# A change to a kernel

A Trainium2 kernel in raw Bass. Each change is traced through the code before it is run; then its result is given, and at the end why.

## The inputs

The reference program's inputs, by name, type and shape:

~~~text
x: float32 [2, 1024, 256]
cond_1024: float32 [2, 256]
L0_cond_Wx: float32 [256, 1024]
L0_cond_Wh: float32 [256, 1024]
L0_cond_b: float32 [1024]
L1_cond_W_router: float32 [8, 512]
L1_cond_router_bias: float32 [8]
L1_cond_s_w1: float32 [2, 512, 256]
L1_cond_s_w3: float32 [2, 512, 256]
L1_cond_s_w2: float32 [2, 256, 512]
L1_cond_r_w1: float32 [8, 256, 256]
L1_cond_r_w2: float32 [8, 256, 256]
~~~

## The kernel

This version passes the check below. Parts that the changes do not touch are left out, as marked.

~~~python
from contextlib import ExitStack
import numpy as np
import concourse.bass as bass
from concourse import mybir
ALU = mybir.AluOpType
ACT = mybir.ActivationFunctionType
F32 = mybir.dt.float32
F16 = mybir.dt.float16
U32 = mybir.dt.uint32
AX = mybir.AxisListType
RMAX = bass.bass_isa.ReduceOp.max
P = 128
B, T, D = 2, 1024, 256
KC = D // P
H4 = 4 * D
MC = H4 // P
HC = KC * B
GATES = MC * B
G, I, F, O = range(4)
PARTS = 3
LOW_COPIES, HIGH_COPIES = 12, 7
APART = 16
BESIDE = 384
LO = 2.0 ** 12
NTOK = B * T
BANK = 512
TS = 64
TT = TS * B
NT = T // TS
HS = 8
PIECES = TS // HS
NE = 8
FSH = 1024
NQ = FSH // P
HR = 256
RC = HR // P
F_OF, G_OF, I_OF, O_OF, C_OF = 1, 2, 3, 4, 5
TF_OF, TO_OF, TC_OF = 1, 2, 3
LOGITS = 1
LT = 3
UP1 = {3 * q + 2: q for q in range(NQ)}
UP3 = {3 * q + 3: q for q in range(NQ)}
SILU = {3 * q + 3: q for q in range(NQ)}
TIMES = {3 * q + 4: q for q in range(NQ)}
DOWN_SH = {3 * q + 7 if q < NQ - 1 else 3 * q + 8: q for q in range(NQ)}
SPREAD = {26: 0, 34: 1, 43: 2, 48: 3}
ROUTED = (27, 30, 35, 39, 44, 49, 53, 57)
UP_R0 = {s: e for e, s in enumerate(ROUTED)}
UP_R1 = {s + 1: e for e, s in enumerate(ROUTED)}
GATE = {s + 2: e for e, s in enumerate(ROUTED)}
DOWN_R0 = {s + 2: e for e, s in enumerate(ROUTED[1:] + (ROUTED[-1] + 2,))}
DOWN_R1 = {s + 1: e for s, e in DOWN_R0.items()}
LAST = max(DOWN_R1)
MF = MC // 2
XW_FIRST = [(1, m) for m in range(MC)] + [(n, m) for n in range(2, NT) for m in range(MF)]
TERMS = ((0, 0), (0, 1), (1, 0))
PIECES_XW = [(m, c, j) for m in range(MF, MC) for c in range(KC) for j in range(len(TERMS))]
PER = KC * len(TERMS)
XW = {0: PIECES_XW[:PER], 4: PIECES_XW[PER:2 * PER]}
XW.update({5 + i: [p] for i, p in enumerate(PIECES_XW[2 * PER:])})
XW_END = {s: p[-1][0] for s, p in XW.items() if p[-1][1:] == (KC - 1, len(TERMS) - 1)}
XMAX_N = 256
NX, NW = KC * NTOK // XMAX_N, KC * H4 // XMAX_N
MAX_OF = NX + NW
SCALES = MAX_OF + 10
HI = {SCALES + 2 + i: i for i in range(NW)}
LO_OF = {SCALES + 3 + i: i for i in range(2 * NW)}
SPLIT_HI, SPLIT_LO = 60, (61, 63)
STAGE_AT = 6
EDGE = {0: 2, 1: 3, TS - 1: 3}
def cond_resid_kernel(nc, xT, condT, wx, wh, bT, wr, rb, sw1, sw3, sw2, rw1, rw2, eye, iota, outT):
    with ExitStack() as ctx:
        def sb(name, shape, dt=F32):
            return ctx.enter_context(nc.sbuf_tensor(name, shape, dt))
        def sem(name):
            return ctx.enter_context(nc.semaphore(name))
        def bank(name, n=1):
            return ctx.enter_context(nc.psum_tensor(name, [P, n * BANK], F32))
        gates = bank("gates", 4)
        up_sh, up_rt, acc_lg, xw_next = (bank(n) for n in ("up_sh", "up_rt", "acc_lg", "xw_next"))
        parts = [gates[:, q * BANK:q * BANK + HC * PARTS] for q in range(4)]
        gi_xw = gates.rearrange("p (q n) -> p q n", n=BANK)[:, G:F, 0:HC * PARTS].rearrange(
            "p q (c j) -> p q c j", j=PARTS)[:, :, :, PARTS - 1]
        f_xw, o_xw = (parts[q].rearrange("p (c j) -> p c j", j=PARTS)[:, :, PARTS - 1] for q in (F, O))
        def beside(q, n, at=BESIDE):
            return gates[:, q * BANK + at:q * BANK + at + n]
        g_sum, i_sum, f_sum = (beside(q, HC * PARTS) for q in (G, I, F))
        fac = beside(I, HC * 3, BESIDE + 32).rearrange("p (c j) -> p c j", j=3)
        tf, o_sum = beside(F, HC, BESIDE + 32), beside(F, HC * PARTS, BESIDE + 64)
        cs = beside(O, HC * 3).rearrange("p (c j) -> p c j", j=3)
        tc = beside(O, HC, BESIDE + 32)
        xw_first = [xw_next[:, 0:TT], up_rt[:, 0:TT]]
        a1, a3 = up_sh[:, 0:TT], up_rt[:, 0:TT]
        acc = acc_lg[:, 0:KC * TT]
        logits = acc_lg[:, KC * TT:KC * TT + NE]
        gb_ps = [up_sh[:, j * TT:(j + 1) * TT] for j in range(4)]
        x_sb = sb("x_sb", [P, KC, NTOK + 2 * TT])
        xw = sb("xw", [P, (T + TS) * GATES])
        cond_sb = sb("cond_sb", [P, HC])
        wx_sb = sb("wx_sb", [P, KC, H4])
        wh_sb = sb("wh_sb", [P, KC, H4])
        wh_hi = sb("wh_hi", [P, KC, H4], F16)
        wh_lo = sb("wh_lo", [P, KC, H4], F16)
        wx_part = [sb("wx_hi", [P, KC, H4], F16), sb("wx_lo", [P, KC, H4], F16)]
        x_part = [sb("x_hi", [P, KC, TT], F16), sb("x_lo", [P, KC, TT], F16)]
        b_sb = sb("b_sb", [P, MC])
        b_twice = sb("b_twice", [P, KC])
        wr_sb = sb("wr_sb", [P, 2 * KC, NE])
        rb_sb = sb("rb_sb", [P, NE])
        sw1_sb = sb("sw1_sb", [P, KC, FSH])
        sw3_sb = sb("sw3_sb", [P, KC, FSH])
        sw2_sb = sb("sw2_sb", [P, NQ, D])
        rw1_sb = sb("rw1_sb", [P, KC, NE * HR])
        rw2_sb = sb("rw2_sb", [P, NE * RC, D])
        eye_sb = sb("eye_sb", [P, P])
        iota_sb = sb("iota_sb", [P, NE])
        wmax = sb("wmax", [P, 3])
        wtop = sb("wtop", [P, 3])
        scale = sb("scale", [P, 4, 3])
        tops, s_wh, s_wx, s_xin = scale[:, 0, :], scale[:, 3, 0:1], scale[:, 3, 1:2], scale[:, 3, 2:3]
        sc = sb("sc", [P, 6])
        unit, one_unit, half_lo, s_wh_lo, wh_g, wh_g_lo = (sc[:, j:j + 1] for j in range(6))
# ... lines 123 to 128 left out
        h_lo, h_hi = hh[:, :, 0, :], hh[:, :, 1, :]
        h32 = sb("h32", [P, 2, HS, HC])
        seeds = sb("seeds", [P, 2, HS, GATES])
# ... lines 132 to 134 left out
        to = sb("to", [P, HC])
        to1 = sb("to1", [P, HC])
        tpart = sb("tpart", [P, NE])
        cexp = sb("cexp", [P, KC, TT])
        h_part = sb("h_part", [P, 2, KC, HS * B])
        x_new = sb("x_new", [P, KC, TT])
        xt = sb("xt", [P, KC, TT])
        rt = sb("rt", [P, 10, NE])
        m8 = sb("m8", [P, 8])
        i8 = sb("i8", [P, 8], U32)
        if8 = sb("if8", [P, 8])
        den = sb("den", [P, 6])
        gfull = sb("gfull", [P, NE])
        th = sb("th", [P, TT])
        uu = sb("uu", [P, 2, TT])
        hid_sh = sb("hid_sh", [P, 2, TT])
        ge = sb("ge", [P, RC, TT])
        hid_rt = sb("hid_rt", [P, 2, RC, TT])
        osb = sb("osb", [P, KC, TT])
        s_lw, s_xw0, s_x = sem("wh_loaded"), sem("wx_loaded"), sem("x_loaded")
        s_in, s_mw = sem("router_loaded"), sem("moe_weights_loaded")
        s_scale, s_hi, s_lo = sem("scales_ready"), sem("weights_hi_ready"), sem("weights_lo_ready")
        s_xmax, s_wxs = sem("x_looked_over"), sem("wx_scale_ready")
        s_parts, s_xpart = sem("next_x_hi_ready"), sem("next_x_in_parts")
        s_link, s_own = sem("vector_setup_step"), sem("vector_step_done")
        s_setup = sem("vector_setup_done")
        s_top = sem("max_over_partitions")
        s_xwp0, s_xwc0 = sem("first_xw_product"), sem("first_xw_copied")
        s_hhi, s_hlo = sem("h_hi_ready"), sem("h_lo_ready")
        s_mul, s_sum, s_tanh = sem("f_g_i_o_multiplied"), sem("f_g_i_o_c_summed"), sem("f_o_c_tanh")
        s_scan, s_seeded = sem("scan_operands_ready"), sem("f_o_seeds_in_place")
        s_piece, s_staged, s_added = sem("piece_of_steps_done"), sem("piece_staged"), sem("h_added_to_x")
        s_xt = sem("tile_copied")
        s_xwp, s_xwe = sem("xw_product"), sem("xw_copied")
        s_cond = sem("cond_spread")
        s_lg, s_lc, s_lt = sem("logits"), sem("logits_clamped"), sem("logits_tanh")
        s_chain = sem("vector_router_step")
        s_gate = sem("gates_ready")
        s_up, s_up3, s_act = sem("up_for_scalar"), sem("up_w3_done"), sem("activated")
        s_hs, s_hr = sem("shared_hidden_step"), sem("routed_hidden_ready")
        s_dn = sem("mixture_summed")
        s_fin, s_st, s_free = sem("tile_finished"), sem("tile_stored"), sem("output_buffer_free")
        def wx_slice(w, i, n):
            w = w[:].rearrange("p k g -> p (k g)")
            return w[:, i * KC * H4 // n:(i + 1) * KC * H4 // n]
        def take_back(eng, s, n):
            eng.wait_ge(s, n)
            eng.sem_inc(s, -n)
        block = ctx.enter_context(nc.Block())
        @block.sync
        def _(sp):
            for dst, src in ((wh_sb[:], wh), (cond_sb[:], condT)):
                sp.dma_start(dst, src).then_inc(s_lw, 16)
            for dst, src in ((x_sb[:, :, 0:TT], xT[:, :, 0:TT]), (wx_sb[:], wx), (b_sb[:], bT)):
                sp.dma_start(dst, src).then_inc(s_xw0, 16)
            for dst, src in ((wr_sb[:], wr), (rb_sb[:], rb), (iota_sb[:], iota), (eye_sb[:], eye)):
                sp.dma_start(dst, src).then_inc(s_in, 16)
            sp.dma_start(x_sb[:, :, TT:NTOK], xT[:, :, TT:NTOK]).then_inc(s_x, 16)
            for dst, src in ((sw1_sb, sw1), (sw3_sb, sw3), (sw2_sb, sw2), (rw1_sb, rw1), (rw2_sb, rw2)):
                sp.dma_start(dst[:], src).then_inc(s_mw, 16)
            for n in range(NT):
                sp.sem_inc(s_free, 1)
                take_back(sp, s_fin, 1)
                sp.dma_start(outT[:, :, n * TT:(n + 1) * TT], osb[:]).then_inc(s_st, 16)
                take_back(sp, s_st, 16)
        @block.gpsimd
        def _(pool):
            g = nc.gpsimd
            g.memset(x_sb[:, :, NTOK:NTOK + 2 * TT], 0.0).then_inc(s_added, 1)
            g.memset(xw[:, T * GATES:(T + TS) * GATES], 0.0).then_inc(s_added, 1)
            pool.wait_ge(s_setup, 1)
            g.partition_all_reduce(wtop[:, 0:1], wmax[:, 0:1], P, RMAX).then_inc(s_top, 1)
            pool.wait_ge(s_xwc0, MC + 1)
            take_back(pool, s_added, 2)
            def stage(q, first):
                g.tensor_copy(seeds[:, q % 2, :, :].rearrange("p s g -> p (s g)"), xw[:, first]).then_inc(s_staged, 1)
            stage(0, slice(GATES, (HS + 1) * GATES))
            def piece(q, tile):
                pool.wait_ge(s_piece, 2 * q + 1)
                first = tile * (TS * GATES) + ((q + 1) * HS + 1) * GATES
                stage(q + 1, slice(first, first + HS * GATES))
                pool.wait_ge(s_piece, 2 * q + 2)
                g.tensor_tensor(h_part[:, q % 2].rearrange("p k (s b) -> p k s b", b=B),
                                h32[:, q % 2, :, :].rearrange("p s (k b) -> p k s b", b=B),
                                half_lo.rearrange("p (k s b) -> p k s b", k=1, s=1).broadcast_to([P, KC, HS, B]),
                                ALU.mult).then_inc(s_added, 1)
                pool.wait_ge(s_added, 2 * q + 1)
                g.tensor_tensor(x_new[:, :, q * HS * B:(q + 1) * HS * B], h_part[:, q % 2],
                                x_sb[:, :, tile * TT + q * HS * B:tile * TT + (q + 1) * HS * B], ALU.add).then_inc(s_added, 1)
            def finish():
                pool.wait_ge(s_added, 2 * PIECES)
                g.tensor_copy(xt[:], x_new[:]).then_inc(s_xt, 1)
                take_back(pool, s_piece, 2 * PIECES)
                take_back(pool, s_added, 2 * PIECES)
            for q in range(PIECES):
                piece(q, 0)
                if q == MAX_OF // HS:
                    pool.wait_ge(s_setup, 3)
                    g.partition_all_reduce(wtop[:, 1:3], wmax[:, 1:3], P, RMAX).then_inc(s_top, 1)
            finish()
            for it in range(1, NT):
                for q in range(PIECES):
                    piece(q, it)
                finish()
        @block.scalar
        def _(act):
            activation = nc.scalar.activation
            nc.scalar.preload_act_table(ACT.Gelu)
            act.wait_ge(s_scale, 4)
            for dst, dst_lo, src, by, by_lo in ((wh_hi[:, :, 0:D], wh_times_lo[:, :, 0:D], wh_sb[:, :, 0:D], wh_g, wh_g_lo),
                                                (wh_hi[:, :, D:H4], wh_times_lo[:, :, D:H4], wh_sb[:, :, D:H4], s_wh, s_wh_lo)):
                activation(dst, src, ACT.Identity, scale=by)
                activation(dst_lo, src, ACT.Identity, scale=by_lo).then_inc(s_hi, 1)
            def last_of(sums):
                return sums.rearrange("p (c j) -> p c j", j=PARTS)[:, :, PARTS - 1]
            def lstm(s):
                act.wait_ge(s_sum, 5 * s + F_OF)
                activation(tf, last_of(f_sum), ACT.Tanh, scale=0.5).then_inc(s_tanh, 1)
                act.wait_ge(s_sum, 5 * s + G_OF)
                activation(addend[:, :, 0:2], last_of(g_sum).rearrange("p (c o) -> p c o", o=1).broadcast_to([P, HC, 2]),
                           ACT.Tanh, scale=0.5).then_inc(s_scan, 1)
                act.wait_ge(s_sum, 5 * s + I_OF)
                activation(fac[:, :, 1], last_of(i_sum), ACT.Tanh, scale=0.5).then_inc(s_scan, 1)
                act.wait_ge(s_sum, 5 * s + O_OF)
                activation(to[:], last_of(o_sum), ACT.Tanh, scale=0.5).then_inc(s_tanh, 1)
                act.wait_ge(s_sum, 5 * s + C_OF)
                activation(tc, cs[:, :, 2], ACT.Tanh, scale=0.5).then_inc(s_tanh, 1)
            def first_tile(s):
                if s < len(XW_FIRST):
                    n, m = XW_FIRST[s]
                    act.wait_ge(s_xwp, s + 1)
                    activation(xw[:, n * TS * GATES:(n + 1) * TS * GATES].rearrange("p (t g) -> p t g", g=GATES)[:, :, m * B:(m + 1) * B],
                               xw_first[s % 2].rearrange("p (t b) -> p t b", b=B), ACT.Identity,
                               bias=b_twice[:, m:m + 1] if m < KC else b_sb[:, m:m + 1], scale=2.0 if m < KC else 1.0).then_inc(s_xwe, 1)
                if s in HI:
                    if HI[s] == 0:
                        act.wait_ge(s_wxs, 1)
                    activation(wx_slice(wx_part[0], HI[s], NW), wx_slice(wx_sb, HI[s], NW), ACT.Identity, scale=s_wx).then_inc(s_hi, 1)
            def mixture(s, xw_at=None):
                if s == LT:
                    act.wait_ge(s_lc, 1)
                    activation(rt[:, 1, :], rt[:, 0, :], ACT.Tanh, scale=-1.0 / 64).then_inc(s_lt, 1)
                if s in UP1:
                    act.wait_ge(s_up, UP1[s] + 1)
                    activation(th[:], a1, ACT.Tanh, scale=0.5).then_inc(s_act, 1)
                if s in XW_END and xw_at is not None:
                    m = XW_END[s]
                    act.wait_ge(s_xwp, m - MF + 1)
                    activation(xw_at[:, :, m * B:(m + 1) * B], xw_next[:, 0:TT].rearrange("p (t b) -> p t b", b=B), ACT.Identity,
                               bias=b_sb[:, m:m + 1], scale=xw_scale[:, 0:1]).then_inc(s_xwe, 1)
                if s in UP_R1:
                    act.wait_ge(s_up, NQ + UP_R1[s] + 1)
                    activation(ge[:], up_rt[:, 0:RC * TT].rearrange("p (c t) -> p c t", c=RC), ACT.Gelu).then_inc(s_act, 1)
            def split_hi(tile):
                activation(x_part[0][:], x_sb[:, :, (tile + 2) * TT:(tile + 3) * TT], ACT.Identity, scale=s_xin).then_inc(s_parts, 1)
            for s in range(TS):
                lstm(s)
# ... lines 292 to 295 left out
            take_back(act, s_xwp, len(XW_FIRST))
            for it in range(1, NT):
                xw_at = xw[:, (it + 1) * (TS * GATES):(it + 2) * (TS * GATES)].rearrange("p (t g) -> p t g", g=GATES)
                for s in range(TS):
                    lstm(s)
                    mixture(s, xw_at)
                    if s == SPLIT_HI and it < NT - 1:
                        split_hi(it)
                take_back(act, s_sum, 5 * TS)
                take_back(act, s_up, NQ + NE)
                take_back(act, s_xwp, MC - MF)
                take_back(act, s_lc, 1)
            for s in range(LAST + 1):
                mixture(s)
        @block.vector
        def _(dve):
            v = nc.vector
            done = [0]
            def of_gi(columns):
                return columns.rearrange("p (q c) -> p q c", c=HC)
            def by_batch(columns):
                return columns.rearrange("p (k b) -> p k b", b=B)
            def link(ins):
                done[0] += 1
                ins.then_inc(s_link, 1)
                dve.wait_ge(s_link, done[0])
            def power(at, *more):
                link(v.tensor_scalar(scale[:, 0, at], wtop[:, at], 2.0 ** -40, None, ALU.max))
                for ins in more:
                    link(ins())
                link(v.tensor_scalar(scale[:, 1, at].bitcast(U32), scale[:, 0, at].bitcast(U32), 0x7F800000, None, ALU.bitwise_and))
                link(v.reciprocal(scale[:, 2, at], scale[:, 1, at]))
                link(v.tensor_scalar(scale[:, 3, at], scale[:, 2, at], 2.0 ** 13, None, ALU.mult))
# ... lines 329 to 336 left out
            dve.wait_ge(s_lw, 32)
            v.tensor_reduce(wmax[:, 0:1], wh_sb[:], AX.XY, ALU.max, apply_absolute_value=True).then_inc(s_setup, 1)
            dve.wait_ge(s_xwp0, 1)
            link(v.tensor_copy(hw0[:], acc_lg[:, 0:GATES]))
            link(v.tensor_scalar(hw0[:, 0:HC], hw0[:, 0:HC], 2.0, None, ALU.mult))
            v.tensor_copy(cexp[:].rearrange("p k (t b) -> p k t b", b=B),
                          cond_sb[:].rearrange("p (k o b) -> p k o b", k=KC, o=1).broadcast_to([P, KC, TS, B])).then_inc(s_cond, 1)
            dve.wait_ge(s_top, 1)
            power(slice(0, 1))
            for dst, src, by in ((unit, s_wh, 2.0), (s_wh_lo, s_wh, LO), (wh_g, s_wh, 2.0)):
                v.tensor_scalar(dst, src, by, None, ALU.mult).then_inc(s_scale, 1)
            v.tensor_scalar(wh_g_lo, s_wh, 2.0 * LO, None, ALU.mult).then_inc(s_scale, 1)
            dve.wait_ge(s_scale, 4)
            link(v.reciprocal(one_unit, unit))
# ... lines 351 to 353 left out
            def first_xw(m):
                dve.wait_ge(s_xwp0, m + 2)
                v.tensor_scalar(xw[:, 0:TS * GATES].rearrange("p (t g) -> p t g", g=GATES)[:, :, m * B:(m + 1) * B],
                                first_banks[m % len(first_banks)][:, 0:TT].rearrange("p (t b) -> p t b", b=B),
                                b_sb[:, m:m + 1], 2.0 if m < KC else 1.0, ALU.add, ALU.mult).then_inc(s_xwc0, 1)
            for j, (lo, hi, chunks) in enumerate(((0, D, range(0, 4)), (D, H4, range(4, MC)))):
                for m in chunks:
                    first_xw(m)
                dve.wait_ge(s_hi, j + 1)
                v.scalar_tensor_tensor(wh_lo[:, :, lo:hi], wh_hi[:, :, lo:hi], -LO, wh_times_lo[:, :, lo:hi],
                                       ALU.mult, ALU.add).then_inc(s_lo, 1)
            dve.wait_ge(s_xwc0, MC)
            v.tensor_tensor(xw[:, 0:GATES], xw[:, 0:GATES], hw0[:], ALU.add).then_inc(s_xwc0, 1)
            take_back(dve, s_lg, 1)
            link(v.tensor_copy(tpart[:], logits))
            dve.wait_ge(s_xwc0, MC + 1)
            v.tensor_copy(gi_xw, of_gi(xw[:, 0:F * HC]))
            v.tensor_copy(f_xw, xw[:, F * HC:O * HC])
            v.tensor_copy(o_xw, xw[:, O * HC:GATES]).then_inc(s_hhi, 1)
            v.memset(hw0[:], 0.0).then_inc(s_hlo, 1)
            lg, nl, e, num, dn, sg, mask, t0, t1, t2 = (rt[:, j, :] for j in range(10))
            total, guarded, inverse, weight, share, half = (den[:, j:j + 1] for j in range(6))
            def mixture(s, ch):
                def chain(ins):
                    ch[0] += 1
                    ins.then_inc(s_chain, 1)
                def chained():
                    dve.wait_ge(s_chain, ch[0])
# ... lines 382 to 415 left out
                if s in SILU:
                    q = SILU[s]
                    dve.wait_ge(s_act, q + 1)
                    v.scalar_tensor_tensor(uu[:, q % 2, :], th[:], 1.0, a1, ALU.add, ALU.mult).then_inc(s_hs, 1)
                if s in TIMES:
                    q = TIMES[s]
                    dve.wait_ge(s_up3, q + 1)
                    dve.wait_ge(s_hs, 2 * q + 1)
                    v.scalar_tensor_tensor(hid_sh[:, q % 2, :], uu[:, q % 2, :], 1.0 / 16, a3, ALU.mult, ALU.mult).then_inc(s_hs, 1)
                if s in GATE:
                    ex = GATE[s]
                    dve.wait_ge(s_act, NQ + ex + 1)
                    v.tensor_tensor(hid_rt[:, ex % 2, :, :], ge[:], gb_ps[ex % 4].rearrange("p (c t) -> p c t", c=1).broadcast_to(
                        [P, RC, TT]), ALU.mult).then_inc(s_hr, 1)
                if s in (4, 5, 7, 8, 10, 11, 13, 14, 16, 20):
                    chained()
# ... lines 432 to 445 left out
                if s == 20:
                    v.scalar_tensor_tensor(gfull[:], t0, weight, t1, ALU.mult, ALU.add).then_inc(s_gate, 1)
                    take_back(dve, s_chain, ch[0])
                if s == LAST - 1:
                    take_back(dve, s_act, NQ + NE)
                    take_back(dve, s_up3, NQ)
                if s == LAST:
                    take_back(dve, s_dn, 1)
                    take_back(dve, s_free, 1)
                    v.tensor_tensor(osb[:], acc.rearrange("p (k t) -> p k t", k=KC), xt[:], ALU.add).then_inc(s_fin, 1)
            def summed(dst, q):
                return v.tensor_tensor_scan(dst, part_fac[:].rearrange("p c j -> p (c j)"), parts[q], 0.0, ALU.mult, ALU.add)
            def lstm(s):
                piece, at = s // HS, s % HS
                dve.wait_ge(s_mul, 4 * s + F_OF)
                summed(f_sum, F).then_inc(s_sum, 1)
                dve.wait_ge(s_mul, 4 * s + G_OF)
                summed(g_sum, G).then_inc(s_sum, 1)
                dve.wait_ge(s_mul, 4 * s + I_OF)
                summed(i_sum, I).then_inc(s_sum, 1)
                dve.wait_ge(s_tanh, 3 * s + TF_OF)
                v.scalar_tensor_tensor(addend[:, :, 2], tf, 1.0, c_now[:], ALU.add, ALU.mult).then_inc(s_scan, 1)
                dve.wait_ge(s_mul, 4 * s + O_OF)
                summed(o_sum, O).then_inc(s_sum, 1)
                dve.wait_ge(s_scan, 3 * s + 3)
                v.tensor_tensor_scan(cs.rearrange("p c j -> p (c j)"), fac.rearrange("p c j -> p (c j)"),
                                     addend[:].rearrange("p c j -> p (c j)"), 0.0, ALU.mult, ALU.add).then_inc(s_sum, 1)
                if at == 0:
                    dve.wait_ge(s_staged, piece + 1)
                v.tensor_copy(gi_xw, of_gi(seeds[:, piece % 2, at, 0:F * HC]))
                dve.wait_ge(s_tanh, 3 * s + TO_OF)
                v.tensor_scalar(to1[:], to[:], 1.0, LO, ALU.add, ALU.mult).then_inc(s_own, 1)
                dve.wait_ge(s_tanh, 3 * s + TC_OF)
                v.scalar_tensor_tensor(h_hi, by_batch(to[:]), 1.0, by_batch(tc), ALU.add, ALU.mult).then_inc(s_hhi, 1)
                h_now = h32[:, piece % 2, at, :]
                dve.wait_ge(s_own, 2 * s + 1)
                v.tensor_tensor(h_now, to1[:], tc, ALU.mult).then_inc(s_own, 1)
                v.tensor_copy(f_xw, seeds[:, piece % 2, at, F * HC:O * HC]).then_inc(s_seeded, 1)
                dve.wait_ge(s_own, 2 * s + 2)
                v.scalar_tensor_tensor(h_lo, h_hi, -LO, by_batch(h_now), ALU.mult, ALU.add).then_inc(s_hlo, 1)
                ins = v.tensor_scalar(c_now[:], cs[:, :, 2], 0.5, None, ALU.mult)
                if at in (STAGE_AT, HS - 1):
                    ins.then_inc(s_piece, 1)
                v.tensor_copy(o_xw, seeds[:, piece % 2, at, O * HC:GATES]).then_inc(s_seeded, 1)
            def round_end():
                take_back(dve, s_mul, 4 * TS)
                take_back(dve, s_tanh, 3 * TS)
                take_back(dve, s_scan, 3 * TS)
                take_back(dve, s_own, 2 * TS)
                take_back(dve, s_staged, PIECES)
            def first_tile(s):
                if s == 0:
                    dve.wait_ge(s_x, 16)
                if s < MAX_OF:
                    k, t = divmod(s * XMAX_N, NTOK)
                    src = x_sb[:, k, t:t + XMAX_N] if s < NX else wx_slice(wx_sb, s - NX, NW)
                    v.tensor_reduce(largest[:, s:s + 1], src, AX.X, ALU.max, apply_absolute_value=True).then_inc(s_xmax, 1)
                if s == MAX_OF:
                    dve.wait_ge(s_xmax, MAX_OF)
                    v.tensor_reduce(wmax[:, 1:2], largest[:, NX:MAX_OF], AX.X, ALU.max).then_inc(s_setup, 1)
                    v.tensor_reduce(wmax[:, 2:3], largest[:, 0:NX], AX.X, ALU.max).then_inc(s_setup, 1)
                if s == SCALES:
                    dve.wait_ge(s_top, 2)
                    power(slice(1, 3), lambda: v.tensor_scalar(scale[:, 0, 2:3], scale[:, 0, 2:3], 1.0, None, ALU.add))
                if s == SCALES + 1:
                    link(v.tensor_tensor(xw_scale[:, 1:2], s_wx, s_xin, ALU.mult))
                    v.reciprocal(xw_scale[:, 0:1], xw_scale[:, 1:2]).then_inc(s_wxs, 1)
                if s in LO_OF:
                    i = LO_OF[s]
# ... lines 515 to 517 left out
            def split_lo(k, tile):
                dve.wait_ge(s_parts, tile + 1)
                ins = v.scalar_tensor_tensor(x_part[1][:, k, :], x_sb[:, k, (tile + 2) * TT:(tile + 3) * TT], s_xin,
                                             x_part[0][:, k, :], ALU.mult, ALU.subtract)
                if k == KC - 1:
                    ins.then_inc(s_xpart, 1)
            for s in range(TS):
                lstm(s)
                first_tile(s)
                if s in SPLIT_LO:
                    split_lo(SPLIT_LO.index(s), 0)
            round_end()
            for it in range(1, NT):
                ch = [0]
                for s in range(TS):
                    lstm(s)
                    mixture(s, ch)
                    if s in SPLIT_LO and it < NT - 1:
                        split_lo(SPLIT_LO.index(s), it)
                round_end()
            ch = [0]
            for s in range(LAST + 1):
                mixture(s, ch)
        @block.tensor
        def _(pe):
            mm = nc.tensor.matmul
            def copies(q, m, n):
                at = gates[:, q * BANK:q * BANK + n * APART].rearrange("p (r w) -> p r w", w=APART)
                return at[:, :, m * B * PARTS:(m + 1) * B * PARTS].rearrange("p r (b j) -> p r b j", j=PARTS)
            def low(q):
                n = LOW_COPIES
                for m in range(KC):
                    for c in range(KC):
                        mm(copies(q, m, n)[:, :, :, 0], wh_lo[:, c, (q * KC + m) * P:(q * KC + m + 1) * P],
                           hh[:, c, 1:2, :].broadcast_to([P, n, B]), start=(m == 0 and c == 0), stop=False, skip_group_check=True)
            def high(q, n):
                for m in range(KC):
                    for c in range(KC):
                        last = mm(copies(q, m, n)[:, :, :, 0:2],
                                  wh_hi[:, c, (q * KC + m) * P:(q * KC + m + 1) * P],
                                  hh[:, c, :, :].rearrange("p (r j) b -> p r b j", r=1).broadcast_to([P, n, B, 2]),
                                  start=False, stop=True, skip_group_check=True)
                return last
            def beside_up(n):
                for j in range(n):
                    mm(up_sh[:, TT:BANK], wh_hi[:, 0, j * P:(j + 1) * P], wh_hi[:, 1, 0:BANK - TT], start=True, stop=True)
            def product(ps, w, at):
                for c in range(KC):
                    last = mm(ps, w[:, c, at:at + P], xt[:, c, :], start=(c == 0), stop=(c == KC - 1))
                return last
            def down(w, hid, first, last):
                for k in range(KC):
                    ins = mm(acc[:, k * TT:(k + 1) * TT], w[:, k * P:(k + 1) * P], hid, start=(first and k == 0), stop=last,
                             skip_group_check=True)
                return ins
            def mixture(s, with_xw):
                if s == LOGITS:
                    take_back(pe, s_xt, 1)
                    for c in range(KC):
                        last = mm(logits, xt[:, c, :], wr_sb[:, c, :], start=(c == 0), stop=(c == KC - 1))
                    last.then_inc(s_lg, 1)
                if s in UP1:
                    q = UP1[s]
                    if q >= 1:
                        pe.wait_ge(s_hs, 2 * q - 1)
                    product(a1, sw1_sb, q * P).then_inc(s_up, 1)
                if s in UP3:
                    q = UP3[s]
                    if q >= 1:
                        pe.wait_ge(s_hs, 2 * q)
                    product(a3, sw3_sb, q * P).then_inc(s_up3, 1)
                if s in DOWN_SH:
                    q = DOWN_SH[s]
                    pe.wait_ge(s_hs, 2 * q + 2)
                    down(sw2_sb[:, q, :], hid_sh[:, q % 2, :], q == 0, False)
                if s in SPREAD:
                    first = 2 * SPREAD[s]
                    if first == 0:
                        take_back(pe, s_gate, 1)
                        pe.wait_ge(s_hs, 2 * NQ - 1)
                    else:
                        pe.wait_ge(s_hr, max(e + 1 for e, at in enumerate(ROUTED) if at < s))
                    for ex in (first, first + 1):
                        mm(gb_ps[ex % 4], gfull[:, ex:ex + 1].broadcast_to([P, P]), eye_sb[:], start=True, stop=True)
                if s in UP_R0:
                    ex = UP_R0[s]
                    if ex >= 1:
                        pe.wait_ge(s_hr, ex)
                    else:
                        pe.wait_ge(s_hs, 2 * NQ)
                    product(up_rt[:, 0:TT], rw1_sb, ex * HR)
                if s in UP_R1:
                    ex = UP_R1[s]
                    product(up_rt[:, TT:2 * TT], rw1_sb, ex * HR + P).then_inc(s_up, 1)
                for step, half_of in ((DOWN_R0, 0), (DOWN_R1, 1)):
                    if s in step:
                        ex = step[s]
                        pe.wait_ge(s_hr, ex + 1)
                        last = down(rw2_sb[:, ex * RC + half_of, :], hid_rt[:, ex % 2, half_of, :], False, s == LAST)
                        if s == LAST:
                            last.then_inc(s_dn, 1)
                if with_xw:
                    if s == 0:
                        take_back(pe, s_xpart, 1)
                    for m, c, j in XW.get(s, []):
                        first, final = (c, j) == (0, 0), (c, j) == (KC - 1, len(TERMS) - 1)
                        if first and m > MF:
                            pe.wait_ge(s_xwe, m - MF)
                        of_w, of_x = TERMS[j]
                        last = mm(xw_next[:, 0:TT], wx_part[of_w][:, c, m * P:(m + 1) * P], x_part[of_x][:, c, :],
                                  start=first, stop=final)
                        if final:
                            last.then_inc(s_xwp, 1)
            pe.wait_ge(s_lw, 32)
            for m in range(MC):
                for c in range(KC):
                    last = mm(acc_lg[:, m * B:(m + 1) * B], wh_sb[:, c, m * P:(m + 1) * P],
                              cond_sb[:, c * B:(c + 1) * B], start=(c == 0), stop=(c == KC - 1))
            last.then_inc(s_xwp0, 1)
            pe.wait_ge(s_xw0, 48)
            for m in range(MC):
                if m >= len(first_banks):
                    pe.wait_ge(s_xwc0, m - len(first_banks) + 1)
                for c in range(KC):
                    last = mm(first_banks[m % len(first_banks)][:, 0:TT], wx_sb[:, c, m * P:(m + 1) * P], x_sb[:, c, 0:TT],
                              start=(c == 0), stop=(c == KC - 1))
                last.then_inc(s_xwp0, 1)
            pe.wait_ge(s_in, 16 * 4)
            pe.wait_ge(s_cond, 1)
            for c in range(KC):
                last = mm(logits, cexp[:, c, :], wr_sb[:, KC + c, :], start=(c == 0), stop=(c == KC - 1))
            last.then_inc(s_lg, 1)
            def lstm(s, tile):
                pe.wait_ge(s_hhi, s + 1)
                low(G)
                low(I)
                if s:
                    pe.wait_ge(s_seeded, 2 * s - 1)
                elif tile:
                    pe.wait_ge(s_seeded, 2 * TS - 1)
                low(F)
                pe.wait_ge(s_hlo, s + 1)
                high(F, 1).then_inc(s_mul, 1)
                high(G, HIGH_COPIES).then_inc(s_mul, 1)
                high(I, 1).then_inc(s_mul, 1)
                if s:
                    pe.wait_ge(s_seeded, 2 * s)
                elif tile:
                    take_back(pe, s_seeded, 2 * TS)
                low(O)
                high(O, HIGH_COPIES).then_inc(s_mul, 1)
            def first_tile(s):
                if s < len(XW_FIRST):
                    n, m = XW_FIRST[s]
                    if s >= 2:
                        pe.wait_ge(s_xwe, s - 1)
                    for c in range(KC):
                        last = mm(xw_first[s % 2], wx_sb[:, c, m * P:(m + 1) * P], x_sb[:, c, n * TT:(n + 1) * TT],
                                  start=(c == 0), stop=(c == KC - 1))
                    last.then_inc(s_xwp, 1)
            pe.wait_ge(s_lo, 2)
            for s in range(TS):
# ... lines 680 to 687 left out
            pe.wait_ge(s_lo, 2 + len(LO_OF))
            for it in range(1, NT):
                for s in range(TS):
                    lstm(s, it)
                    mixture(s, True)
                    if s in EDGE:
                        beside_up(EDGE[s])
                take_back(pe, s_hhi, TS)
                take_back(pe, s_hlo, TS)
                take_back(pe, s_xwe, MC - MF)
                take_back(pe, s_hs, 2 * NQ)
                take_back(pe, s_hr, NE)
            for s in range(LAST + 1):
                mixture(s, False)
def kernel(x, cond_1024, L0_cond_Wx, L0_cond_Wh, L0_cond_b, L1_cond_W_router, L1_cond_router_bias,
           L1_cond_s_w1, L1_cond_s_w3, L1_cond_s_w2, L1_cond_r_w1, L1_cond_r_w2):
    import concourse.bacc as bacc
    from concourse.bass_utils import run_bass_kernel_spmd
    def rows(a):
        a = np.asarray(a)
        return np.ascontiguousarray(a.reshape(a.shape[0] // P, P, -1).transpose(1, 0, 2))
    def gate_order(a):
        a = np.asarray(a)
        return np.concatenate([a[..., 3 * D:], a[..., :3 * D]], axis=-1)
    s_w1, s_w3, s_w2, r_w1, r_w2 = (np.asarray(a) for a in (L1_cond_s_w1, L1_cond_s_w3, L1_cond_s_w2, L1_cond_r_w1, L1_cond_r_w2))
    arrays = {
        "xT": rows(np.asarray(x).transpose(2, 1, 0).reshape(D, NTOK)),
        "condT": rows(np.asarray(cond_1024).T).reshape(P, HC),
        "wx": rows(gate_order(L0_cond_Wx)),
        "wh": rows(gate_order(L0_cond_Wh)),
        "bT": np.ascontiguousarray(gate_order(L0_cond_b).reshape(MC, P).T),
        "wr": rows(np.asarray(L1_cond_W_router).T),
        "rb": np.ascontiguousarray(np.broadcast_to(np.asarray(L1_cond_router_bias), (P, NE))),
        "sw1": rows(s_w1.reshape(FSH, D).T),
        "sw3": rows(s_w3.reshape(FSH, D).T),
        "sw2": rows(s_w2.transpose(0, 2, 1).reshape(FSH, D)),
        "rw1": rows(r_w1.reshape(NE * HR, D).T),
        "rw2": rows(r_w2.transpose(0, 2, 1).reshape(NE * HR, D)),
        "eye": np.eye(P, dtype=np.float32),
        "iota": np.ascontiguousarray(np.broadcast_to(np.arange(NE, dtype=np.float32), (P, NE))),
    }
    nc = bacc.Bacc("TRN2", target_bir_lowering=False, num_devices=1)
    args = [nc.dram_tensor(n, a.shape, mybir.dt.from_np(a.dtype), kind="ExternalInput").ap() for n, a in arrays.items()]
    args.append(nc.dram_tensor("outT", (P, KC, NTOK), F32, kind="ExternalOutput").ap())
    cond_resid_kernel(nc, *args)
    r = run_bass_kernel_spmd(nc, [arrays], core_ids=[0])
    got = r.results[0]["outT"]
    return np.ascontiguousarray(got.transpose(1, 0, 2).reshape(D, T, B).transpose(2, 1, 0))
~~~

## The check

Each version is built for the chip and then run in the instruction-level simulator with its race detector on. The run must end, and the outputs must be finite and agree with the reference within bounds. A version can fail by a data race, a semaphore race, a deadlock, NaN or inf, wrong values, a read of memory that it has not written, or a refusal by the build. The simulator fills memory that was never written with NaN and refuses most reads of bytes that still belong to an earlier tile.

## Change 1, to the kernel above

~~~diff
--- before.py
+++ after.py
@@ -68,6 +68,7 @@
 SPLIT_HI, SPLIT_LO = 60, (61, 63)
 STAGE_AT = 6
 EDGE = {0: 2, 1: 3, TS - 1: 3}
+LATE_BANKS, LAG, WARM = 5, 2, 8
 def cond_resid_kernel(nc, xT, condT, wx, wh, bT, wr, rb, sw1, sw3, sw2, rw1, rw2, eye, iota, outT):
     with ExitStack() as ctx:
         def sb(name, shape, dt=F32):
@@ -94,6 +95,8 @@
         acc = acc_lg[:, 0:KC * TT]
         logits = acc_lg[:, KC * TT:KC * TT + NE]
         gb_ps = [up_sh[:, j * TT:(j + 1) * TT] for j in range(4)]
+        late_up = [(up_sh, up_rt, xw_next, gates[:, 0:BANK], gates[:, BANK:2 * BANK])[j % LATE_BANKS][:, 0:2 * TT] for j in range(NE + NQ)]
+        late_gb = [gates[:, 2 * BANK + e * TT:2 * BANK + (e + 1) * TT] for e in range(NE)]
         x_sb = sb("x_sb", [P, KC, NTOK + 2 * TT])
         xw = sb("xw", [P, (T + TS) * GATES])
         cond_sb = sb("cond_sb", [P, HC])
@@ -151,6 +154,10 @@
         ge = sb("ge", [P, RC, TT])
         hid_rt = sb("hid_rt", [P, 2, RC, TT])
         osb = sb("osb", [P, KC, TT])
+        def late(j, n=1):
+            return xw[:, j * TT:(j + n) * TT]
+        late_th, late_uu, late_hs = ([late(3 * q + j) for q in range(NQ)] for j in range(3))
+        late_ge, late_hr = ([late(3 * NQ + 4 * e + 2 * j, 2).rearrange("p (c t) -> p c t", c=RC) for e in range(NE)] for j in range(2))
         s_lw, s_xw0, s_x = sem("wh_loaded"), sem("wx_loaded"), sem("x_loaded")
         s_in, s_mw = sem("router_loaded"), sem("moe_weights_loaded")
         s_scale, s_hi, s_lo = sem("scales_ready"), sem("weights_hi_ready"), sem("weights_lo_ready")
@@ -173,6 +180,7 @@
         s_up, s_up3, s_act = sem("up_for_scalar"), sem("up_w3_done"), sem("activated")
         s_hs, s_hr = sem("shared_hidden_step"), sem("routed_hidden_ready")
         s_dn = sem("mixture_summed")
+        s_gb = sem("late_gates_spread")
         s_fin, s_st, s_free = sem("tile_finished"), sem("tile_stored"), sem("output_buffer_free")
         def wx_slice(w, i, n):
             w = w[:].rearrange("p k g -> p (k g)")
@@ -192,11 +200,16 @@
             sp.dma_start(x_sb[:, :, TT:NTOK], xT[:, :, TT:NTOK]).then_inc(s_x, 16)
             for dst, src in ((sw1_sb, sw1), (sw3_sb, sw3), (sw2_sb, sw2), (rw1_sb, rw1), (rw2_sb, rw2)):
                 sp.dma_start(dst[:], src).then_inc(s_mw, 16)
-            for n in range(NT):
+            for n in range(NT - 1):
                 sp.sem_inc(s_free, 1)
                 take_back(sp, s_fin, 1)
                 sp.dma_start(outT[:, :, n * TT:(n + 1) * TT], osb[:]).then_inc(s_st, 16)
                 take_back(sp, s_st, 16)
+            sp.sem_inc(s_free, 1)
+            for c in range(KC):
+                sp.wait_ge(s_fin, c + 1)
+                sp.dma_start(outT[:, c, (NT - 1) * TT:NTOK], osb[:, c, :]).then_inc(s_st, 16)
+            sp.wait_ge(s_st, 16 * KC)
         @block.gpsimd
         def _(pool):
             g = nc.gpsimd
@@ -232,10 +245,12 @@
                     pool.wait_ge(s_setup, 3)
                     g.partition_all_reduce(wtop[:, 1:3], wmax[:, 1:3], P, RMAX).then_inc(s_top, 1)
             finish()
-            for it in range(1, NT):
+            for it in range(1, NT - 1):
                 for q in range(PIECES):
                     piece(q, it)
                 finish()
+            for q in range(PIECES - 1):
+                piece(q, NT - 1)
         @block.scalar
         def _(act):
             activation = nc.scalar.activation
@@ -305,8 +320,14 @@
                 take_back(act, s_up, NQ + NE)
                 take_back(act, s_xwp, MC - MF)
                 take_back(act, s_lc, 1)
-            for s in range(LAST + 1):
-                mixture(s)
+            act.wait_ge(s_lc, 1)
+            activation(rt[:, 1, :], rt[:, 0, :], ACT.Tanh, scale=-1.0 / 64).then_inc(s_lt, 1)
+            for e in range(NE):
+                act.wait_ge(s_up, e + 1)
+                activation(late_ge[e], late_up[e].rearrange("p (c t) -> p c t", c=RC), ACT.Gelu).then_inc(s_act, 1)
+            for q in range(NQ):
+                act.wait_ge(s_up, NE + q + 1)
+                activation(late_th[q], late_up[NE + q][:, 0:TT], ACT.Tanh, scale=0.5).then_inc(s_act, 1)
         @block.vector
         def _(dve):
             v = nc.vector
@@ -455,7 +476,7 @@
                     v.tensor_tensor(osb[:], acc.rearrange("p (k t) -> p k t", k=KC), xt[:], ALU.add).then_inc(s_fin, 1)
             def summed(dst, q):
                 return v.tensor_tensor_scan(dst, part_fac[:].rearrange("p c j -> p (c j)"), parts[q], 0.0, ALU.mult, ALU.add)
-            def lstm(s):
+            def lstm(s, final=False):
                 piece, at = s // HS, s % HS
                 dve.wait_ge(s_mul, 4 * s + F_OF)
                 summed(f_sum, F).then_inc(s_sum, 1)
@@ -472,14 +493,27 @@
                                      addend[:].rearrange("p c j -> p (c j)"), 0.0, ALU.mult, ALU.add).then_inc(s_sum, 1)
                 if at == 0:
                     dve.wait_ge(s_staged, piece + 1)
-                v.tensor_copy(gi_xw, of_gi(seeds[:, piece % 2, at, 0:F * HC]))
+                if final:
+                    for c in range(KC):
+                        v.scalar_tensor_tensor(x_new[:, c, TT - HS * B:TT - B].rearrange("p (s b) -> p s b", b=B),
+                                               h32[:, piece % 2, 0:HS - 1, c * B:(c + 1) * B], half_lo,
+                                               x_sb[:, c, NTOK - HS * B:NTOK - B].rearrange("p (s b) -> p s b", b=B),
+                                               ALU.mult, ALU.add).then_inc(s_xt, 1)
+                else:
+                    v.tensor_copy(gi_xw, of_gi(seeds[:, piece % 2, at, 0:F * HC]))
                 dve.wait_ge(s_tanh, 3 * s + TO_OF)
                 v.tensor_scalar(to1[:], to[:], 1.0, LO, ALU.add, ALU.mult).then_inc(s_own, 1)
                 dve.wait_ge(s_tanh, 3 * s + TC_OF)
-                v.scalar_tensor_tensor(h_hi, by_batch(to[:]), 1.0, by_batch(tc), ALU.add, ALU.mult).then_inc(s_hhi, 1)
+                if not final:
+                    v.scalar_tensor_tensor(h_hi, by_batch(to[:]), 1.0, by_batch(tc), ALU.add, ALU.mult).then_inc(s_hhi, 1)
                 h_now = h32[:, piece % 2, at, :]
                 dve.wait_ge(s_own, 2 * s + 1)
                 v.tensor_tensor(h_now, to1[:], tc, ALU.mult).then_inc(s_own, 1)
+                if final:
+                    dve.wait_ge(s_own, 2 * s + 2)
+                    v.scalar_tensor_tensor(x_new[:, :, TT - B:TT], by_batch(h_now), half_lo, x_sb[:, :, NTOK - B:NTOK],
+                                           ALU.mult, ALU.add).then_inc(s_xt, 1)
+                    return
                 v.tensor_copy(f_xw, seeds[:, piece % 2, at, F * HC:O * HC]).then_inc(s_seeded, 1)
                 dve.wait_ge(s_own, 2 * s + 2)
                 v.scalar_tensor_tensor(h_lo, h_hi, -LO, by_batch(h_now), ALU.mult, ALU.add).then_inc(s_hlo, 1)
@@ -530,14 +564,67 @@
             for it in range(1, NT):
                 ch = [0]
                 for s in range(TS):
-                    lstm(s)
+                    lstm(s, it == NT - 1 and s == TS - 1)
                     mixture(s, ch)
                     if s in SPLIT_LO and it < NT - 1:
                         split_lo(SPLIT_LO.index(s), it)
-                round_end()
-            ch = [0]
-            for s in range(LAST + 1):
-                mixture(s, ch)
+                if it < NT - 1:
+                    round_end()
+            late_done = [0]
+            def late_link(ins, wait=True):
+                late_done[0] += 1
+                ins.then_inc(s_chain, 1)
+                if wait:
+                    dve.wait_ge(s_chain, late_done[0])
+            take_back(dve, s_lg, 1)
+            late_link(v.tensor_tensor(t0, logits, tpart[:], ALU.add))
+            v.tensor_scalar(lg, t0, 80.0, -80.0, ALU.min, ALU.max).then_inc(s_lc, 1)
+            dve.wait_ge(s_lt, 1)
+            late_link(v.tensor_scalar(num, nl, 1.0, None, ALU.add), False)
+            late_link(v.tensor_scalar(dn, nl, -1.0, 1.0, ALU.mult, ALU.add))
+            late_link(v.reciprocal(t0, dn))
+            late_link(v.tensor_tensor(e, num, t0, ALU.mult))
+            for _ in range(2):
+                late_link(v.tensor_tensor(t0, e, e, ALU.mult))
+                late_link(v.tensor_tensor(e, t0, t0, ALU.mult))
+            late_link(v.tensor_tensor(t0, e, e, ALU.mult))
+            late_link(v.tensor_scalar(t1, t0, 1.0, None, ALU.add))
+            late_link(v.reciprocal(sg, t1))
+            late_link(v.tensor_tensor(t0, sg, rb_sb[:], ALU.add))
+            late_link(v.max(m8[:], t0))
+            late_link(v.max_index(i8[:], m8[:], t0))
+            late_link(v.tensor_copy(if8[:], i8[:]))
+            late_link(v.tensor_scalar(t1, iota_sb[:], if8[:, 0:1], None, ALU.is_equal))
+            late_link(v.scalar_tensor_tensor(mask, iota_sb[:], if8[:, 1:2], t1, ALU.is_equal, ALU.add))
+            late_link(v.tensor_tensor(t0, sg, mask, ALU.mult))
+            late_link(v.tensor_reduce(total, t0, AX.X, ALU.add))
+            late_link(v.tensor_scalar(guarded, total, 1e-9, None, ALU.add), False)
+            late_link(v.tensor_scalar(share, total, 1e-9, 0.25, ALU.is_gt, ALU.mult), False)
+            late_link(v.tensor_scalar(half, total, 1e-9, 0.125, ALU.is_le, ALU.mult))
+            late_link(v.reciprocal(inverse, guarded), False)
+            late_link(v.tensor_scalar(t1, mask, half, None, ALU.mult))
+            late_link(v.tensor_tensor(weight, inverse, share, ALU.mult))
+            v.scalar_tensor_tensor(gfull[:], t0, weight, t1, ALU.mult, ALU.add).then_inc(s_gate, 1)
+            def shared(q):
+                dve.wait_ge(s_act, NE + q + 1)
+                v.scalar_tensor_tensor(late_uu[q], late_th[q], 1.0, late_up[NE + q][:, 0:TT], ALU.add, ALU.mult).then_inc(s_hs, 1)
+                dve.wait_ge(s_hs, 2 * q + 1)
+                v.scalar_tensor_tensor(late_hs[q], late_uu[q], 1.0 / 16, late_up[NE + q][:, TT:2 * TT], ALU.mult, ALU.mult).then_inc(s_hs, 1)
+            def routed(e):
+                dve.wait_ge(s_gb, 1)
+                v.tensor_tensor(late_hr[e], late_ge[e], late_gb[e].rearrange("p (c t) -> p c t", c=1).broadcast_to([P, RC, TT]),
+                                ALU.mult).then_inc(s_hr, 1)
+            for q in range(NQ):
+                if q == NQ - 1:
+                    routed(NE - 2)
+                    routed(NE - 1)
+                shared(q)
+                if 1 <= q < NQ - 1:
+                    routed(q - 1)
+            dve.wait_ge(s_free, 1)
+            dve.wait_ge(s_dn, 1)
+            for c in range(KC):
+                v.tensor_tensor(osb[:, c, :], acc[:, c * TT:(c + 1) * TT], x_new[:, c, :], ALU.add).then_inc(s_fin, 1)
         @block.tensor
         def _(pe):
             mm = nc.tensor.matmul
@@ -697,8 +784,57 @@
                 take_back(pe, s_xwe, MC - MF)
                 take_back(pe, s_hs, 2 * NQ)
                 take_back(pe, s_hr, NE)
-            for s in range(LAST + 1):
-                mixture(s, False)
+            beside_up(WARM)
+            def late_product(ps, w, at):
+                for c in range(KC):
+                    last = mm(ps, w[:, c, at:at + P], x_new[:, c, :], start=(c == 0), stop=(c == KC - 1))
+                return last
+            def routed_up(e):
+                if e >= LATE_BANKS:
+                    pe.wait_ge(s_act, e - LATE_BANKS + 1)
+                late_product(late_up[e][:, 0:TT], rw1_sb, e * HR)
+                late_product(late_up[e][:, TT:2 * TT], rw1_sb, e * HR + P).then_inc(s_up, 1)
+            def shared_up(q):
+                if q < LATE_BANKS:
+                    pe.wait_ge(s_act, NE + q - LATE_BANKS + 1)
+                else:
+                    pe.wait_ge(s_hs, 2 * (q - LATE_BANKS) + 2)
+                late_product(late_up[NE + q][:, 0:TT], sw1_sb, q * P)
+                late_product(late_up[NE + q][:, TT:2 * TT], sw3_sb, q * P).then_inc(s_up, 1)
+            def shared_down(q):
+                pe.wait_ge(s_hs, 2 * q + 2)
+                for c in range(KC):
+                    ins = mm(acc[:, c * TT:(c + 1) * TT], sw2_sb[:, q, c * P:(c + 1) * P], late_hs[q], start=(q == 0 and c == 0),
+                             stop=(q == NQ - 1), skip_group_check=True)
+                if q == NQ - 1:
+                    ins.then_inc(s_dn, 1)
+            def routed_down(e):
+                pe.wait_ge(s_hr, e + 1)
+                for half_of in range(RC):
+                    for c in range(KC):
+                        mm(acc[:, c * TT:(c + 1) * TT], rw2_sb[:, e * RC + half_of, c * P:(c + 1) * P], late_hr[e][:, half_of, :],
+                           start=False, stop=False, skip_group_check=True)
+            take_back(pe, s_xt, KC + 1)
+            pe.wait_ge(s_added, 2 * (PIECES - 1))
+            for c in range(KC):
+                last = mm(logits, x_new[:, c, :], wr_sb[:, c, :], start=(c == 0), stop=(c == KC - 1))
+            last.then_inc(s_lg, 1)
+            for e in range(NE):
+                routed_up(e)
+            for q in range(NQ):
+                shared_up(q)
+                if q == LAG - 1:
+                    pe.wait_ge(s_gate, 1)
+                    for e in range(NE):
+                        last = mm(late_gb[e], gfull[:, e:e + 1].broadcast_to([P, P]), eye_sb[:], start=True, stop=True)
+                    last.then_inc(s_gb, 1)
+                if q >= LAG:
+                    shared_down(q - LAG)
+                    routed_down(q - LAG)
+            shared_down(NQ - 2)
+            routed_down(NE - 2)
+            routed_down(NE - 1)
+            shared_down(NQ - 1)
 def kernel(x, cond_1024, L0_cond_Wx, L0_cond_Wh, L0_cond_b, L1_cond_W_router, L1_cond_router_bias,
            L1_cond_s_w1, L1_cond_s_w3, L1_cond_s_w2, L1_cond_r_w1, L1_cond_r_w2):
     import concourse.bacc as bacc
~~~

### Trace

1. Hunks in order.
- Constants LATE_BANKS=5, LAG=2, WARM=8.
- `late_up`: 16 views over up_sh, up_rt, xw_next and gates banks 0 and 1. `late_gb`: 8 views over gates banks 2 and 3.
- `late(j, n)`: views of xw for th, uu, hs, ge, hr. New semaphore s_gb.
- Sync: 15 looped stores, then two per-chunk stores waiting on s_fin 1 and 2.
- Pool: the last tile does pieces 0 to 6 and no finish().
- Scalar: one router Tanh, 8 Gelus, 8 Tanhs replace the last mixture.
- Vector: lstm(final) writes x_new and increments s_xt; round_end skipped for tile 15; straight-line router, shared/routed, two output adds.
- Tensor: warm matmuls, then late logits and up products on x_new, and spread and down products.

2. Index ranges. The highest late index is 24+4*7+2, two wide, so xw columns end at 56*128=7168 of 17408. Are those columns still wanted? In tile 15 Pool stages from 15*1024=15360 upward, and Scalar's `xw_at` writes 16384:17408. Columns below 7168 belong to tiles 0 to 6, consumed long before through s_staged. Slots 3q, 3q+1, 3q+2 and 24+4e, 26+4e never overlap. No allocation grows.

3. Last recurrent step, semaphore totals. `lstm(s)` on Tensor waits `s_hhi, s + 1`; one increment is carried into each tile and steps 0 to 62 add 63, making 64. The skipped h_hi at step 63 leaves exactly TS for `take_back(pe, s_hhi, TS)`. s_hlo is the same, since `return` precedes h_lo. s_sum still receives five increments at step 63, so Scalar's take back of 320 is met. s_seeded is taken back only at the start of a later tile, so its remainder is harmless. s_staged: one carried in plus seven from pieces 0 to 6 gives 8, and step 56 waits for 8. Pool piece 6 waits s_piece 14, which step 55 supplies.

4. x_new bytes. Pool pieces 0 to 6 write columns 0:112. The final branch writes 112:126 from h32 slot 7%2=1, rows 0 to 6, and 126:128 from h_now. Are the h32 rows finished? Step 62 waits `s_own, 2 * s + 2` after its h_now, and step 63 follows on Vector. The last write waits s_own 128 itself. Shapes are [P,7,2] against [P,14] split by b=2, and [P,2,2] against x_new[:, :, 126:128]. The old reader of x_new, Pool's copy to xt for tile 14, raised s_xt, which Tensor takes at step 1 of tile 15, and Vector waits s_mul later than that. The value is h*half_lo + x, as in Pool.

5. Can Tensor read x_new early? `take_back(pe, s_xt, KC + 1)` wants 3: two from the loop, one from the last write. The tile 14 count was already taken. `pe.wait_ge(s_added, 14)`: could the old 16 of tile 14 meet it? Pool's take back in finish() precedes piece(0, 15)'s staging, which Vector needs at step 8 of tile 15. So the value seen counts only the seven pieces of tile 15.

6. PSUM reuse at the start of the tail. The WARM matmuls write up_sh columns 128:512; the DVE gate reads there raised s_hr, taken back first. up_rt's Gelu is ordered through s_act and s_hr, xw_next through s_xwe 4. Banks 0 to 3 of gates: the last readers are the scans, Scalar's tanhs and h_now's read of tc, all before the third s_xt. acc was read for osb at step 62, behind that same chain on Vector, with Vector's later waits between. These closings reach every bank that is rewritten.

7. Bank rotation. routed_up(5) waits s_act 1, the Gelu of 0, both in bank 0. routed_up(7) waits 3. shared_up(0) is index 8, bank 3, previously routed 3: wait s_act 8-5+1=4. shared_up(4), index 12, bank 2, previously routed 7: wait 8. shared_up(5), index 13, bank 3, previously shared 0: wait s_hs 2, after both Vector reads, which themselves follow Scalar's Tanh. Within a bank, the second product's start clears bits but not data, as the Trainium skill's PSUM page states, and the first product is complete. Both products are written before s_up lets a reader in, so no two engines share a bank at once.

8. Stale counters. s_act was reduced by 16 at step 61, before the tail. s_hs and s_hr were taken back by Tensor before any tail s_up, hence before Vector's increments. s_chain was cleared at step 20. Scalar's `take_back(act, s_up, 16)` may run beside the first late s_up increment: can that increment meet its wait? Scalar already waited for 16 inside UP_R1 of step 58, so the wait is satisfied regardless, and the subtraction keeps the sum right. s_lc is alike: Scalar observed its 1 at step 3. The handling of s_lt and s_lg per tile lies in left-out mixture lines; no guess is made.

9. Deadlock walk. Tensor: logits, 8 routed ups, shared_up 0 and 1, wait s_gate. Scalar needs s_lc, which Vector gives after s_lg; the router then needs only s_lt. gfull then releases the spread and s_gb. At q=2 shared_down(0) needs s_hs 2, from act 9; routed_down(0) needs Vector's shared(1), whose up is issued. At q=5 routed_down(3) needs shared(4) done first: issued. At q=7 routed_down(5) follows shared(6): issued. Then shared_down(6), routed 6 and 7 (Vector does them before shared(7)), shared_down(7), s_dn. Every e and q appears once; no cycle.

10. Accumulation. shared_down(0) with c=0 starts and clears the whole acc bank's bits; c=1 finds clear bits and overwrites; the rest add. Logits share the bank, but Vector read them before s_gate. late_gb starts touch banks 2 and 3 only, with no open group there.

11. Router arithmetic. (1+nl)/(1-nl) with nl=tanh(-l/64) is exp(-l/32); two loops of two squarings plus one give power 32. Each dependent Vector operation follows a waited link; num, guarded, share and inverse are covered by the next waited count. The Trainium skill warns that Vector's DRAIN does not make same-engine read-after-write safe, and the waits supply that. Each Vector instruction has at most one PSUM tensor input.

12. Store. s_free: Vector takes the fifteenth at step 62; the sixteenth comes after tile 14's store completes. Two s_fin increments release disjoint osb chunks; s_st is awaited only at the full 32, so the shared count cannot mislead.

13. Weighing. Counts, banks, ranges and values all close. The riskiest new access is Tensor's read of x_new, written by both Pool and Vector; `take_back(pe, s_xt, KC + 1)` with `pe.wait_ge(s_added, 2 * (PIECES - 1))` closes it. The forecast is a pass, with a residual risk in concurrent take backs and the left-out mixture lines.

Verdict before the run: it passes the check (chance of passing: 84 in 100).

### Result

The version passed the check. It also gave the right result on a Trainium2 chip.

## Why change 1 passed

A near version failed with a data race:

~~~text
PsumBankConflict: PSUM bank conflict (core 0): Activation READ(gates) and the earlier PE WRITE(gates) both use PSUM bank 0, partitions 0-31, and nothing orders them: the earlier instruction is PE instruction #35286 and engine Activation is only synchronized with PE instructions through #35284.
Prior Instruction I-79725 :  PE Matmult out=[dt.float32@gates_set+128:[[2048, 128], [1, 128]]] in=[dt.float32@x_new_set+128:[[256, 128], [1, 128]], dt.float32@sw3_sb_set+1024:[[2048, 128], [1, 128]]] start_tensor_calc=False stop_tensor_calc=True tile_size=(128, 128) tile_position=(0, 0)  update:S[up_w3_done]++1
[cut]
~~~

From that version to this one:

~~~diff
--- before.py
+++ after.py
@@ -609,5 +609,4 @@
                 dve.wait_ge(s_act, NE + q + 1)
                 v.scalar_tensor_tensor(late_uu[q], late_th[q], 1.0, late_up[NE + q][:, 0:TT], ALU.add, ALU.mult).then_inc(s_hs, 1)
-                dve.wait_ge(s_up3, q + 1)
                 dve.wait_ge(s_hs, 2 * q + 1)
                 v.scalar_tensor_tensor(late_hs[q], late_uu[q], 1.0 / 16, late_up[NE + q][:, TT:2 * TT], ALU.mult, ALU.mult).then_inc(s_hs, 1)
@@ -624,6 +623,6 @@
                     routed(q - 1)
             dve.wait_ge(s_free, 1)
+            dve.wait_ge(s_dn, 1)
             for c in range(KC):
-                dve.wait_ge(s_dn, c + 1)
                 v.tensor_tensor(osb[:, c, :], acc[:, c * TT:(c + 1) * TT], x_new[:, c, :], ALU.add).then_inc(s_fin, 1)
         @block.tensor
@@ -801,6 +800,6 @@
                 else:
                     pe.wait_ge(s_hs, 2 * (q - LATE_BANKS) + 2)
-                late_product(late_up[NE + q][:, 0:TT], sw1_sb, q * P).then_inc(s_up, 1)
-                late_product(late_up[NE + q][:, TT:2 * TT], sw3_sb, q * P).then_inc(s_up3, 1)
+                late_product(late_up[NE + q][:, 0:TT], sw1_sb, q * P)
+                late_product(late_up[NE + q][:, TT:2 * TT], sw3_sb, q * P).then_inc(s_up, 1)
             def shared_down(q):
                 pe.wait_ge(s_hs, 2 * q + 2)
@@ -808,6 +807,6 @@
                     ins = mm(acc[:, c * TT:(c + 1) * TT], sw2_sb[:, q, c * P:(c + 1) * P], late_hs[q], start=(q == 0 and c == 0),
                              stop=(q == NQ - 1), skip_group_check=True)
-                    if q == NQ - 1:
-                        ins.then_inc(s_dn, 1)
+                if q == NQ - 1:
+                    ins.then_inc(s_dn, 1)
             def routed_down(e):
                 pe.wait_ge(s_hr, e + 1)
~~~

The easiest place to break is a `late_up` bank that gets two products while Scalar reads it. For shared chunk q, w1 fills columns 0:128 and w3 columns 128:256 of one bank. Scalar's `activation(late_th[q], late_up[NE + q][:, 0:TT], ACT.Tanh, scale=0.5)` reads only the first half.

The near version put `.then_inc(s_up, 1)` on the w1 product, and w3 raised s_up3, for which only Vector waited. Its message names an Activation read of gates bank 0 and PE #35286: out at gates +128, operand sw3 +1024, x_new +128. That is q=0, c=1, with late index 8 and 8%5=3, the view `gates[:, 0:BANK]`. The read is likely that Tanh, and #35284, up to which Scalar is synchronized, likely the last w1 matmul.

The message sets the rule by bank and partitions. The Trainium skill's PSUM page agrees: a TensorE write and a ScalarE read in one bank and quadrant collide even at disjoint columns.

Here `late_product(late_up[NE + q][:, TT:2 * TT], sw3_sb, q * P).then_inc(s_up, 1)` signals after both products, so `act.wait_ge(s_up, NE + q + 1)` covers both. Vector's w3 read follows s_act, hence s_up, so `dve.wait_ge(s_up3, q + 1)` could go. Reuse is held by waits on s_act or s_hs. The near version on a chip: not run.

The trace in hindsight. The forecast was right. Step 7 decided it: "Both products are written before s_up lets a reader in", which is the property the near version lacked.



The recount agrees: late views end at 56*128=7168, shared index 8 waits s_act 4, index 13 waits s_hs 2, and s_xt reaches 3. Step 8 left s_lt and s_lg open because their per-tile handling is in left-out mixture lines; the passing run settles that the check finds no fault there. The separate chip run gave the right result.

To carry over. When two matmul products share a PSUM bank and quadrant and another engine reads one of them, check that what it waits for covers every matmul into that bank that is not itself held behind the read, not only the last one into the columns it reads.
